# Transformer layer: causal multi-head attention plus top-2 mixture-of-experts feed-forward

A Trainium2 kernel in raw Bass, and a series of changes to it. Each change is traced through the code, then its result is given.

One list, `SCHED`, fixes the program: every engine walks it in the same order and emits only its own share of each part, and counting semaphores join the shares. Attention runs as 16 units of four heads in ten steps each; scores go to the two `sc` buffers, ScalarE takes the exponential, Pool or VectorE masks diagonal blocks, and `values` accumulate in `ov`. Transposes, projections, maxima and `down` products share three `aux` banks, which `aux_free` returns to TensorE by `aux_d` or `aux_a`. Normalised tokens are scattered to the DRAM buffer `xs`, cleared beforehand in 13 pieces of 768 rows whose last column names a spare destination, and expert blocks of 256 rows are loaded from it. Pool sends results to `ys` in 128-row chunks over six lanes, each with its own `returned` semaphore.

## The inputs

The reference program's inputs, by name, type and shape:

~~~text
L0_attn_x: float32 [4, 1024, 128]
L0_attn_w_qkv: float32 [128, 384]
L0_attn_w_proj: float32 [128, 128]
L0_attn_b_proj: float32 [128]
L0_ffn_Wg: float32 [8, 128]
L0_ffn_W1: float32 [8, 128, 512]
L0_ffn_b1: float32 [8, 512]
L0_ffn_W2: float32 [8, 512, 128]
L0_ffn_b2: float32 [8, 128]
~~~

## The kernel

This version passes the check below. Parts that the changes do not touch are left out, as marked.

~~~python
from contextlib import ExitStack
import concourse.bass as bass
import numpy as np
from concourse import mybir
F32 = mybir.dt.float32
F32R = mybir.dt.float32r
BF16 = mybir.dt.bfloat16
I32 = mybir.dt.int32
ACT = mybir.ActivationFunctionType
ALU = mybir.AluOpType
AX = mybir.AxisListType
B, T, C = 4, 1024, 128
TOK = B * T
P = 128
NT = TOK // P
TPB = T // P
H, D = 16, 8
HG = 4
G4 = H // HG
UNITS = B * G4
E, I = 8, 512
CH = I // P
W = 512
EPS = 1e-5
SCALE = float(D) ** -0.5
LOW = -3.0e38
MASKED = -1.0e30
BK = 256
TOPK = 2
NBLK = (TOPK * TOK - E) // BK + E
GB = 4
FILL = 384
SLOTS = NBLK * BK
XW = C + 1
SPARE = 6
BACK = TOPK * TOK + SPARE * P
THR = TOK // BK
VD = D + 1
VPAD = 32
K_ID, K_MASK, K_U, K_ONE = 0, P, P + W, 2 * P + W
K_RANK = 3 * P + W
K_THR = K_RANK + E
K_LOWER = K_THR + THR
K_BLK = K_LOWER + E * E
K_DEST = K_BLK + NBLK
CONSTS = K_DEST + TOPK * NT + SPARE
SUB = []
# ... lines 48 to 53 left out
NS = len(SUB)
COLS = [sum(x[2] for x in pieces) for c, pieces in SUB]
DIAG = [s for s, (c, pieces) in enumerate(SUB) if pieces[0][1] == P * pieces[0][0]]
SECOND = 3
MAXES = [[(0, 0, P, 0), (2, 0, 3 * P, 0)], [(3, 0, W, 0)], [(1, 0, 2 * P, 0), (5, W, 2 * P, 0)]] + \
        [[(i, 0, W, 1)] for i in range(4, TPB)] + [[(4, W, P, 0), (6, W, 3 * P, 0)], [(7, W, W, 0)]]
NM = HG * len(MAXES)
HALF_M = HG * 3
EARLY_M = 18
FFN_UNIT = list(range(3, UNITS - 1))
GROUP_OF = {u: f for f, u in enumerate(FFN_UNIT)}
NGRP = len(FFN_UNIT)
FIRST = [NBLK * f // NGRP for f in range(NGRP + 1)]
VG_TILES = [[TPB * b + t for t in x] for b in range(B) for x in ((0, 1, 2), (3, 4, 5), (6, 7))]
NORM_TILES = [range(0, 4), range(4, 8)] + [range(TPB * b, TPB * b + TPB) for b in range(1, B)]
PIECES = 13
SCATTERS = (1, 2)
VECTOR_NORMS = 3
BESIDE_M = 3
ROUTE = 12
def blocks_of(f):
    return range(FIRST[f], FIRST[f + 1])
def uses(f, i):
    return sum(FIRST[g + 1] - FIRST[g] > i for g in range(f + 1))
def user_before(f, i):
    for g in range(f - 1, -1, -1):
        if FIRST[g + 1] - FIRST[g] > i:
            return g, FIRST[g] + i
    return None
def sent(lane, f):
    return len(range(lane, BK // P * FIRST[f], SPARE))
def half_of(f, i):
    return [b for b in blocks_of(f) if (b - FIRST[f]) // 2 == i]
def maxima():
    return [("max", n, m) for n in range(UNITS) for m in range(NM)]
def with_negations(group):
    return list(group) + [("negate", x[1], int(x[2] == NM - 1)) for x in group if x[2] in (HALF_M - 1, NM - 1)]
def setup_parts():
    parts = [("stats", 0), ("stats", 1), ("weights",), ("norm", 0), ("norm", 1), ("warm", -1, -3, 11)]
    parts += [("xt", 0), ("warm", -1, -2, 3), ("xt", 1)]
    parts += [("qk", 0, j, c) for c in range(2) for j in range(2)]
    parts += [("relay", 0)] + [("fetch", e) for e in range(E)] + [("relay", 1)]
    parts += [("clear", i) for i in range(6)]
    parts += [("vg", 0), ("stats", 2), ("vg", 1), ("vg", 2), ("stats", 3), ("norm", 2), ("norm", 3)]
    parts.append(("warm", -1, 0, 28))
    early = maxima()[:EARLY_M]
    for i, x in enumerate(early):
        parts.extend(AHEAD.get(i, []))
        if i > 0:
            parts.append(("warm", -1, i, 2))
        parts.extend(with_negations([x]))
        if i + 1 == HALF_M + 1:
            parts.append(("rows", 0, 0))
    parts.extend(AHEAD[EARLY_M])
    return parts
AHEAD = {0: [("xt", 2)], 2: [("xt", 3)], 4: [("stats", 4), ("norm", 4), ("vg", 3)], 6: [("vg", 4)], 7: [("vg", 5)],
         8: [("xt", 4)], 10: [("xt", 5)], 12: [("vg", 6)], 13: [("vg", 7)], 14: [("vg", 8)], 16: [("xt", 6)],
         EARLY_M: [("xt", 7)]}
BESIDE = {
    (0, 0): [("vg", 9), ("vg", 10), ("relay", 2), ("w1", 0), ("clear", 6), ("clear", 7)],
    (0, 1): [("vg", 11), ("route", 0), ("route", 1), ("w1", 1), ("clear", 8), ("clear", 9)],
    (0, 2): [("route", 2), ("route", 3), ("w1", 2), ("w1_out", 0), ("clear", 10), ("clear", 11)],
    (0, 3): [("route", 4), ("gate",), ("w1", 3), ("w1_out", 1), ("clear", 12)],
    (0, 4): [("prefix",), ("w1_out", 2)],
    (0, 5): [("route", 5), ("route", 6), ("w1_out", 3)],
    (0, 6): [("route", 7), ("route", 8), ("route", 9), ("w1", 4)],
    (0, 7): [("route", 10), ("route", 11), ("w1", 5), ("w1_out", 4)],
    (0, 8): [("w1", 6), ("w1_out", 5)],
    (0, 9): [("w1", 7), ("w1_out", 6)],
    (1, 0): [("w1_out", 7), ("bias_out",)],
}
def row_phase(n, s, maxima):
    low, high = [x for x in maxima if x[2] % HG < 2], [x for x in maxima if x[2] % HG >= 2]
    first = [(low, 1), (high, 0)] if len(low) >= len(high) else [(high, 0), (low, 1)]
    parts = []
    for beside, half in first:
        parts += beside[:1] + [("scores", n, s, half)] + beside[1:]
    return parts
def counts(n):
    if n in GROUP_OF and GROUP_OF[n] > 0:
        rest = NM - BESIDE_M * len(blocks_of(GROUP_OF[n]))
        return [rest * (i + 1) // NS - rest * i // NS for i in range(NS)]
    first = [9, 9] if n == 0 else [5, 4]
    rest = 0 if n == UNITS - 1 else 27 - (BESIDE_M * len(blocks_of(0)) if n == FFN_UNIT[0] else 0)
    return first + [rest * (i + 1) // 8 - rest * i // 8 for i in range(8)]
def unit_parts(n, stream):
    parts, f, nf = [], GROUP_OF.get(n), GROUP_OF.get(n + 1)
    late_rows = []
    def take(count):
        group = with_negations([next(stream) for _ in range(count)])
        late_rows.extend(("rows",) + x[1:] for x in group if x[0] == "negate")
        return group
    def late_values():
        if n > 0:
            parts.extend([("values", n - 1, NS - 1), ("evacuate", n - 1, 1)])
# ... lines 149 to 153 left out
            if b - FIRST[f] == 1:
                late_values()
            parts.extend(take(BESIDE_M))
        if f + 1 < NGRP:
            parts.append(("load_up", f + 1))
    subs = [(b, u) for b in blocks_of(f) for u in range(BK // P)] if f is not None else []
    step_of = [4, 4, 5, 5, 6, 6] if f == 0 else list(range(2, 8)) if len(subs) == 6 else list(range(1, 9))
    for s in range(NS):
        due, late_rows[:] = list(late_rows), []
        group = take(counts(n)[s])
        parts.append(("step", n, s))
        only = [x for x in group if x[0] == "max"]
        parts.extend(row_phase(n, s, only[:4]))
# ... lines 167 to 189 left out
        if s == 7 and n % G4 == G4 - 1:
            parts.append(("columns", n // G4, 0))
        if s == NS - 1 and n == UNITS - 1:
            parts.append(("project", B - 1, 0))
        if (n, s) in ((2, 3), (2, 7)):
            parts.append(("load_up", 0) if s == 3 else ("load_down", 0))
        if f == 0 and s == 0:
            parts.append(("load_rows", 0))
        if f == 0 and s in (3, 5, 7, 8):
            parts.append(("reload", (3, 5, 7, 8).index(s)))
        if f == 0 and s in (2, 3):
            parts.append(("rows_in", 0, s - 2))
        if f == 0 and s == 3:
            for b in blocks_of(0):
                parts.append(("hidden", 0, b))
                parts.extend(take(BESIDE_M))
            parts.append(("load_up", 1))
        if s == (9 if f == 0 else 8) and f is not None and f + 1 < NGRP:
            parts.append(("load_down", f + 1))
        if nf and s == 6:
            parts.append(("load_rows", nf))
        if (n, s) == (SCATTERS[0] - 1, NS - 1):
            parts.extend(("scatter", t, k) for k in range(TOPK) for t in range(NT))
        if n == UNITS - 1 and s in (0, 2):
            parts.extend(("fetch_back", b) for b in range(B) if (b > 0) == (s > 0))
        if n == UNITS - 1 and s in (2, 4, 6, 8):
            b = (2, 4, 6, 8).index(s)
            parts.append(("combine", b))
            if b < B - 1:
                parts.append(("store", b, 0))
    parts.extend(late_rows)
    return parts
def aim(n, s):
    return 2900 if n in GROUP_OF else 3300 if n == UNITS - 1 else 4000
def array_use(part):
    what = part[0]
    if what == "scores":
        return COLS[part[2]] // 2
    if what == "values":
        return 4 * COLS[part[2]]
    if what == "max":
        return W // 4
    return {"turn": 1024, "xt": 1024, "columns": 1024, "rows_in": 1024, "project": 2048, "down": 2048, "rows": 256,
            "qk": 3 * W, "vg": 9 * (C + E), "hidden": 12 * BK}.get(what, 0)
def fill(parts):
    out = []
    for i, x in enumerate(parts):
        if x[0] != "step":
            out.append(x)
            continue
        end = next((j for j in range(i + 1, len(parts)) if parts[j][0] == "step" or parts[j][0] == "hidden"), len(parts))
        n, s = x[1:]
        short = aim(n, s) - sum(array_use(y) for y in parts[i:end])
        if short > 0:
            out.append(("warm", n, s, -(-short // FILL)))
    return out
def schedule():
    parts, stream = setup_parts(), iter(maxima()[EARLY_M:])
    for n in range(UNITS):
        parts += unit_parts(n, stream)
    n = UNITS - 1
    parts += [("store", B - 1, 0), ("values", n, NS - 1), ("warm", n, NS, 4), ("evacuate", n, 1), ("turn", n, 1),
              ("warm", n, NS + 1, 4), ("columns", B - 1, 1), ("warm", n, NS + 2, 3), ("project", B - 1, 1),
              ("store", B - 1, 1)]
    return fill(parts)
SCHED = schedule()
FREES = {"xt": "D", "qk": "D", "vg": "A", "max": "D", "prefix": "D", "rows": "A", "turn": "D", "columns": "A",
         "project": "D", "rows_in": "D", "down": "D"}
AUX = [x for x in SCHED if x[0] in FREES]
AUXI = {x: i for i, x in enumerate(AUX)}
NEXT_AUX = {x: next((y for y in SCHED[i:] if y[0] in FREES), None) for i, x in enumerate(SCHED) if x[0] == "warm"}
D_AFTER = {x: sum(FREES[y[0]] == "D" for y in AUX[:i + 1]) for i, x in enumerate(AUX)}
A_AFTER = {x: sum(FREES[y[0]] == "A" for y in AUX[:i + 1]) for i, x in enumerate(AUX)}
PAIRS = [x for x in SCHED if x[0] in ("scores", "hidden")]
PAIRI = {x: i for i, x in enumerate(PAIRS)}
HIGH = {x: i for i, x in enumerate(x for x in SCHED if x[0] in ("xt", "qk", "rows_in"))}
NORMS = {x: i for i, x in enumerate(x for x in SCHED if x[0] == "norm")}
STATS = {x: i for i, x in enumerate(x for x in SCHED if x[0] == "stats")}
XT = {x: i for i, x in enumerate(x for x in SCHED if x[0] == "xt")}
VALS = {x: i for i, x in enumerate(x for x in SCHED if x[0] == "values")}
EVAC = {x: i for i, x in enumerate(x for x in SCHED if x[0] == "evacuate")}
SELS = {x: i for i, x in enumerate(x for x in SCHED if x[0] == "scores" and x[2] in DIAG and x[1] not in SCATTERS)}
CLEARS = {x: i for i, x in enumerate(x for x in SCHED if x[0] == "scores" and x[2] in DIAG and x[1] in SCATTERS)}
TURNS = {x: i for i, x in enumerate(x for x in SCHED if x[0] == "turn")}
PROJ = {x: i for i, x in enumerate(x for x in SCHED if x[0] == "project")}
ROWS = {x: i for i, x in enumerate(x for x in SCHED if x[0] == "rows")}
RELAYS = [x for x in SCHED if x[0] == "relay"]
LAST_MAX = {(n, c): max(D_AFTER["max", n, m] for m in (range(HALF_M) if c == 0 else range(HALF_M, NM)))
            for n in range(UNITS) for c in range(2)}
def both(table, n, s):
    return max(table["scores", n, s, half] for half in range(2)) + 1
def norm_of(r):
    return next(i for i, tiles in enumerate(NORM_TILES) if 4 * r in tiles)
def relays(n):
    return 16 * (6 + 7 * (n // 3))
def wait(eng, sem, value):
    if value > 0:
        eng.wait_ge(sem, value)
def bcast(ap, n):
    return ap.unsqueeze(len(ap.shape)).to_broadcast([*ap.shape, n])
def mid(ap, n):
    return ap.unsqueeze(1).to_broadcast([ap.shape[0], n, ap.shape[1]])
def layer_kernel(nc, x, w_qkv, w_proj, b_proj, Wg, W1, b1, W2, b2, consts, out):
    ctx = ExitStack()
    with ctx:
        def sb(name, shape, dt=F32):
            return ctx.enter_context(nc.sbuf_tensor(name, shape, dt))
        def sem(name):
            return ctx.enter_context(nc.semaphore(name))
# ... lines 299 to 345 left out
        def gtile(i):
            return tmp[:, i * NT * E:(i + 1) * NT * E].rearrange("p (t e) -> p t e", e=E)
# ... lines 348 to 360 left out
        sc = [ctx.enter_context(nc.psum_tensor(f"sc{i}", [P, 2, W], F32)) for i in range(2)]
        aux = [ctx.enter_context(nc.psum_tensor(f"aux{i}", [P, W], F32)) for i in range(3)]
        ov = ctx.enter_context(nc.psum_tensor("ov", [P, W], F32))
        w1_scr = nc.dram_tensor("w1_scr", [E, P, 2 * I], F32, kind="Internal").ap()
        b1_scr = nc.dram_tensor("b1_scr", [P, E, CH], F32, kind="Internal").ap()
        b2_scr = nc.dram_tensor("b2_scr", [E, C], F32, kind="Internal").ap()
        xs = nc.dram_tensor("xs", [SLOTS, XW], F32, kind="Internal").ap()
        ys = nc.dram_tensor("ys", [BACK, C], F32, kind="Internal").ap()
# ... lines 369 to 392 left out
        block = ctx.enter_context(nc.Block())
        def bank(part):
            return aux[AUXI[part] % 3]
        def pair(part):
            return sc[PAIRI[part] % 2]
        @block.sync
        def _(sp):
# ... lines 400 to 410 left out
            for part in SCHED:
                what = part[0]
                if what == "relay":
# ... lines 414 to 417 left out
                    else:
                        sp.wait_ge(sc_ready, both(PAIRI, n - 3, NS - 1))
                    if n % G4 == 0:
                        sp.wait_ge(aux_d, D_AFTER["qk", n // G4, 1, 1])
# ... lines 422 to 436 left out
                    e = part[1]
                    sp.dma_start(w1_in[:, e, :], W1[e]).then_inc(w1_loaded, 16)
                elif what == "clear":
                    i = part[1]
                    sp.wait_ge(zrow_zero, 1)
                    sp.wait_ge(dest_set, 2)
                    sp.dma_start(xs.rearrange("(g p v) c -> g p v c", p=P, v=SPARE)[i], zrow).then_inc(xs_zero, 16)
                elif what == "rows":
                    n, c = part[1:]
                    sp.wait_ge(aux_a, A_AFTER[part])
                    sp.dma_start(qT[n % 3][3:P:4, W * c:W * c + W].bitcast(F32), mT[:, :].bitcast(F32)) \
                        .then_inc(rows_set[c], 16)
                elif what == "w1_out":
# ... lines 450 to 453 left out
                elif what == "reload":
                    b = part[1]
                    if b == 0:
                        sp.wait_ge(scattered, 16 * TOPK * NT)
                    sp.dma_start(res[:, TPB * b:TPB * b + TPB, :], x_v[:, b]).then_inc(reloaded[b], 16)
                elif what == "load_rows":
                    f = part[1]
                    if f == 0:
                        sp.wait_ge(scattered, 16 * TOPK * NT)
                    else:
                        sp.wait_ge(aux_ready, AUXI["rows_in", f - 1, 1] + 1)
                        sp.wait_ge(back_ready, f)
                    sp.dma_start(xsin[:, 0:2 * len(blocks_of(f)), :],
                                 xs[BK * FIRST[f]:BK * FIRST[f + 1]].rearrange("(t p) c -> p t c", p=P)) \
                        .then_inc(rows_loaded, 16)
                elif what == "load_up":
# ... lines 470 to 473 left out
                    for i, b in enumerate(blocks_of(f)):
                        if user_before(f, i):
                            sp.wait_ge(sc_ready, PAIRI[("hidden",) + user_before(f, i)] + 1)
                        experts[b] = sp.value_load(eb[0:1, b:b + 1], min_val=0, max_val=E - 1)
                        sp.dma_start(w1b[i][:, :, :].bitcast(F32).rearrange("p a i -> p (a i)"),
# ... lines 479 to 513 left out
        def _(pool):
# ... lines 515 to 522 left out
            for part in SCHED:
                what = part[0]
                if what == "stats":
                    i = part[1]
                    t = slice(NORM_TILES[i][0], NORM_TILES[i][-1] + 1)
                    pool.wait_ge(mv_ready, i + 1)
                    nc.gpsimd.tensor_scalar(veps[:, t], meanvar[:, t, 1], EPS, None, ALU.add).then_inc(pchain, 1)
                    chains += 1
                    pool.wait_ge(pchain, chains)
                    nc.gpsimd.tensor_tensor(rstd[:, t], veps[:, t], half_[:, 0:len(NORM_TILES[i])], ALU.pow) \
                        .then_inc(rstd_ready, 1)
                elif what == "norm" and part[1] >= VECTOR_NORMS:
                    i = part[1]
                    pool.wait_ge(rstd_ready, i + 1)
                    for t in NORM_TILES[i]:
                        last_ = nc.gpsimd.tensor_scalar(xn[:, t, :], xn[:, t, :], meanvar[:, t, 0:1], rstd[:, t:t + 1],
# ... lines 539 to 541 left out
                elif what == "weights":
                    pool.wait_ge(wh_done, 1)
                    nc.gpsimd.tensor_tensor(wl[:, :], wall[:, :], wh[:, :].bitcast(F32), ALU.subtract).then_inc(wl_done, 1)
                    pool.wait_ge(b_loaded, 32)
                    nc.gpsimd.tensor_tensor(b2s, b2s, bps, ALU.add).then_inc(b_summed, 1)
                    nc.gpsimd.memset(zrow[:, :, 0:C], 0.0).then_inc(zrow_zero, 1)
                    pool.wait_ge(c_loaded, 16)
                    nc.gpsimd.tensor_copy(zrow[:, :, C], spare).then_inc(dest_set, 1)
                    nc.gpsimd.tensor_copy(xrow[:, :, C], dest[0]).then_inc(dest_set, 1)
                elif what == "w1":
                    e = part[1]
                    pool.wait_ge(w1h_done, e + 1)
                    nc.gpsimd.tensor_tensor(w1b[e % GB][:, 1, :], w1_in[:, e, :], w1b[e % GB][:, 0, :].bitcast(F32),
                                            ALU.subtract).then_inc(w1l_done, 1)
                elif what == "scatter":
                    t, k = part[1:]
                    if (t, k) == (0, 0):
                        pool.wait_ge(slots_ready, 1)
                        for i, tiles in enumerate(NORM_TILES):
                            pool.wait_ge(xn_ready[i], len(tiles) // 4)
                        pool.wait_ge(xs_zero, 16 * PIECES)
                    if (t, k) == (0, 1):
                        pool.wait_ge(scattered, 16 * NT)
                        nc.gpsimd.tensor_copy(xrow[:, :, C], dest[1]).then_inc(dest_set, 1)
                        pool.wait_ge(dest_set, 3)
                    nc.gpsimd.indirect_dma_start(
                        out=xs[:, :], out_offset=bass.IndirectOffsetOnAxis(ap=posi[:, k, t:t + 1], axis=0),
                        in_=xrow[:, t, :], in_offset=None).then_inc(scattered, 16)
                elif part in SELS:
                    s, half = part[2:]
                    pool.wait_ge(sc_done, PAIRI[part] + 1)
                    for _, _, _, at in SUB[s][1]:
                        block_ = probs[:, s % 2, 2 * half:2 * half + 2, at:at + P]
# ... lines 575 to 577 left out
                elif what == "rows_in" and part[2] == 1:
                    f = part[1]
                    subs = BK // P * len(blocks_of(f))
                    pool.wait_ge(rows_loaded, 16 * (f + 1))
                    nc.gpsimd.tensor_copy(back[:, f % 2, 0:subs], xsin[:, 0:subs, C]).then_inc(back_ready, 1)
                elif what == "send":
                    f, b, u = part[1:]
                    i = BK // P * (b - FIRST[f]) + u
                    pool.wait_ge(back_ready, f + 1)
                    pool.wait_ge(aux_d, D_AFTER["down", f, b, u])
                    lane, turn_ = (BK // P * b + u) % SPARE, (BK // P * b + u) // SPARE
                    wait(pool, returned[lane], 16 * turn_)
                    nc.gpsimd.indirect_dma_start(
                        out=ys[:, :], out_offset=bass.IndirectOffsetOnAxis(ap=back[:, f % 2, i:i + 1], axis=0),
                        in_=ysb[:, i, :], in_offset=None).then_inc(returned[lane], 16)
        @block.scalar
        def _(act):
# ... lines 595 to 599 left out
            one = kT[0][:, 0:1].bitcast(F32)
            nc.scalar.copy(v[:, :], one.to_broadcast([P, NT * H * VD + VPAD])).then_inc(v_ones, 1)
            for part in SCHED:
                what = part[0]
# ... lines 604 to 609 left out
                elif what == "weights":
                    act.wait_ge(wall_ready, 1)
                    nc.scalar.copy(wh[:, :], wall[:, :]).then_inc(wh_done, 1)
                elif what == "xt":
                    r = part[1]
                    act.wait_ge(aux_ready, AUXI[part] + 1)
                    nc.scalar.copy(xh[:, W * r:W * r + W], bank(part)[:, :]).then_inc(high_done, 1)
                elif what == "qk":
                    b, j, c = part[1:]
                    act.wait_ge(aux_ready, AUXI[part] + 1)
                    if b > 0:
                        act.wait_ge(relayed[(G4 * b - 1) % 3], relays(G4 * b - 1))
                    nc.scalar.copy(kqh[:, j, W * c:W * c + W], bank(part)[:, :]).then_inc(high_done, 1)
                elif what == "vg":
                    tiles = VG_TILES[part[1]]
# ... lines 625 to 630 left out
                    nc.scalar.copy(dst[:, :, :, 0:D], src[:, :, 0:C].rearrange("p t (h d) -> p t h d", d=D))
                    nc.scalar.copy(logits[:, t0:t0 + m, :], src[:, :, C:C + E]).then_inc(aux_a, 1)
                elif what == "w1":
                    e = part[1]
# ... lines 635 to 642 left out
                elif what == "rows":
                    act.wait_ge(aux_ready, AUXI[part] + 1)
                    i = ROWS[part]
                    for c in range(2):
                        before = sum(1 for x, k in ROWS.items() if k < i and x[2] == c)
                        wait(act, rows_set[c], 16 * before)
                    nc.scalar.copy(mT[:, :].bitcast(F32R), bank(part)[:, 0:P]).then_inc(aux_a, 1)
                elif what == "scores":
                    n, s, half = part[1:]
                    cols = COLS[s]
                    act.wait_ge(sc_ready, PAIRI[part] + 1)
                    if s >= 2:
                        act.wait_ge(pv_done, VALS["values", n, s - 2] + 1)
                    elif n > 0:
                        act.wait_ge(pv_done, VALS["values", n - 1, NS - 2 + s] + 1)
                    nc.scalar.activation(probs[:, s % 2, 2 * half:2 * half + 2, 0:cols], pair(part)[:, :, 0:cols],
                                         ACT.Exp).then_inc(sc_done, 1)
                elif what == "hidden":
                    f, b = part[1:]
                    act.wait_ge(sc_ready, PAIRI[part] + 1)
                    i = b - FIRST[f]
                    act.wait_ge(down_loaded[i], 48 * uses(f, i))
# ... lines 665 to 668 left out
                    for ch in range(CH):
                        last_ = nc.scalar.activation(hid[:, i, ch, :],
                                                     pair(part)[:, ch // 2, BK * (ch % 2):BK * (ch % 2) + BK],
                                                     ACT.Gelu, bias=bias[i][:, ch:ch + 1])
                    last_.then_inc(sc_done, 1)
                elif what == "evacuate":
                    n, c = part[1:]
                    act.wait_ge(pv_done, VALS["values", n, SECOND - 1 if c == 0 else NS - 1] + 1)
                    if (n, c) == (0, 0):
                        act.wait_ge(b_summed, 1)
# ... lines 679 to 681 left out
                elif what == "rows_in":
# ... lines 683 to 685 left out
                    if f > 0:
                        act.wait_ge(sc_ready, PAIRI["hidden", f - 1, half_of(f - 1, i)[-1]] + 1)
                    nc.scalar.copy(xsh[:, W * i:W * i + cols], bank(part)[:, 0:cols]).then_inc(high_done, 1)
                elif what == "columns":
                    b, c = part[1:]
                    act.wait_ge(aux_ready, AUXI[part] + 1)
                    nc.scalar.copy(attnT[:, W * c:W * c + W], bank(part)[:, :]).then_inc(aux_a, 1)
        @block.tensor
        def _(pe):
            def aux_free(part):
                i = AUXI[part] - 3
                if i >= 0:
                    if FREES[AUX[i][0]] == "D":
                        pe.wait_ge(aux_d, D_AFTER[AUX[i]])
                    else:
                        pe.wait_ge(aux_a, A_AFTER[AUX[i]])
            def split_product(out_, wh_, wl_, mh, ml):
                nc.tensor.matmul(out_, wh_, mh, start=True, stop=False)
                nc.tensor.matmul(out_, wh_, ml, start=False, stop=False)
                return nc.tensor.matmul(out_, wl_, mh, start=False, stop=True)
            def split_tokens(dst, tok):
                nc.tensor.matmul(dst, xh[:, tok], wh[:, 2 * C:3 * C + E], start=True, stop=False)
                nc.tensor.matmul(dst, xh[:, tok], wl[:, 2 * C:3 * C + E], start=False, stop=False)
                return nc.tensor.matmul(dst, xl[:, tok], wh[:, 2 * C:3 * C + E], start=False, stop=True)
            pe.wait_ge(c_loaded, 16)
            pe.wait_ge(s_loaded, 32)
            nc.tensor.transpose(ov[:, 0:P], small, ident).then_inc(smallT_ready, 1)
            for part in SCHED:
                what = part[0]
# ... lines 715 to 722 left out
                elif what == "qk":
                    b, j, c = part[1:]
                    if b == 0:
                        pe.wait_ge(wl_done, 1)
                    pe.wait_ge(aux_d, D_AFTER["xt", 2 * b + c])
                    tok = slice(T * b + W * c, T * b + W * c + W)
                    split_product(bank(part)[:, :], wh[:, C * j:C * j + C], wl[:, C * j:C * j + C],
                                  xh[:, tok], xl[:, tok]).then_inc(aux_ready, 1)
                elif what == "vg":
                    for i, t in enumerate(VG_TILES[part[1]]):
                        tok = slice(P * t, P * t + P)
                        dst = bank(part)[:, (C + E) * i:(C + E) * (i + 1)]
                        if i == 0:
                            pe.wait_ge(aux_d, D_AFTER["xt", VG_TILES[part[1]][-1] // 4])
                        last_ = split_tokens(dst, tok)
                    last_.then_inc(aux_ready, 1)
# ... lines 739 to 753 left out
                elif what == "prefix":
                    pe.wait_ge(cnt_ready, 1)
                    nc.tensor.matmul(bank(part)[:, 0:E], causal, cnt8, start=True, stop=True)
                    nc.tensor.matmul(bank(part)[:, E:2 * E], ones, cnt8, start=True, stop=True).then_inc(aux_ready, 1)
                elif what == "scores":
                    n, s, half = part[1:]
                    wait(pe, sc_done, PAIRI[part] - 1)
                    if s in (0, SECOND):
                        pe.wait_ge(rows_set[s // SECOND], 16 * (n + 1))
                    for j, q, cols, at in SUB[s][1]:
                        for h in (2 * half, 2 * half + 1):
# ... lines 765 to 767 left out
                    last_.then_inc(sc_ready, 1)
                elif what == "values":
                    n, s = part[1:]
                    c, pieces = SUB[s]
                    if pieces[0][0] == 0 and ("evacuate", n - 1 + c, 1 - c) in EVAC:
                        pe.wait_ge(ot_evac, EVAC["evacuate", n - 1 + c, 1 - c] + 1)
                    if s in DIAG and n in SCATTERS:
                        pe.wait_ge(cleared, both(CLEARS, n, s))
                    elif s in DIAG:
                        pe.wait_ge(sel_done, both(SELS, n, s))
                    else:
                        pe.wait_ge(sc_done, both(PAIRI, n, s))
                    for j, q, cols, at in pieces:
                        for h in range(HG):
                            vat = H * VD * (TPB * (n // G4) + j) + VD * (HG * (n % G4) + h)
                            last_ = nc.tensor.matmul(ov[32 * h:32 * h + 32, W - cols:W], v[:, vat:vat + 32],
                                                     probs[:, s % 2, h, at:at + cols], start=(j == 0),
                                                     stop=(s in (SECOND - 1, NS - 1)))
                    last_.then_inc(pv_done, 1)
                elif what == "warm":
                    unit = NEXT_AUX[part]
                    if part[1] < 0:
                        src = kT[0] if part[2] < 0 else wh
                        if part[2] == -3:
                            pe.wait_ge(zeroed, 1)
                        for _ in range(part[3]):
                            nc.tensor.matmul(sc[1][:, 1, 0:FILL], src[:, 0:P], src[:, 0:FILL], start=True, stop=True)
                    elif unit:
                        aux_free(unit)
                        for _ in range(part[3]):
                            nc.tensor.matmul(bank(unit)[:, 0:FILL], wh[:, 0:P], wh[:, 0:FILL], start=True, stop=True)
                elif what == "turn":
                    n, c = part[1:]
                    pe.wait_ge(ot_evac, EVAC["evacuate", n, c] + 1)
                    for t in range(4):
                        last_ = nc.tensor.transpose(bank(part)[:, P * t:P * t + P], ot[:, c, P * t:P * t + P], ident)
                    last_.then_inc(aux_ready, 1)
# ... lines 805 to 827 left out
                elif what == "hidden":
                    f, b = part[1:]
                    wait(pe, sc_done, PAIRI[part] - 1)
                    i = b - FIRST[f]
                    pe.wait_ge(up_loaded[i], 16 * uses(f, i))
                    pe.wait_ge(aux_d, D_AFTER["rows_in", f, i // 2])
                    cols = slice(BK * i, BK * i + BK)
                    for ch in range(CH):
# ... lines 836 to 839 left out
                elif what == "down":
                    f, b, u = part[1:]
                    pe.wait_ge(sc_done, PAIRI["hidden", f, b] + 1)
                    i = b - FIRST[f]
                    pe.wait_ge(down_loaded[i], 48 * uses(f, i))
# ... lines 845 to 849 left out
        def _(dve):
            links = [0]
            def link(ins):
                links[0] += 1
                ins.then_inc(chain, 1)
                dve.wait_ge(chain, links[0])
            def best(top, rank, values_):
                link(nc.vector.reduce_max(top, values_, axis=AX.X))
                link(nc.vector.tensor_tensor(eq, values_, bcast(top, E), ALU.is_equal))
                link(nc.vector.tensor_tensor(eq, eq, mid(rank8, NT), ALU.mult))
                link(nc.vector.reduce_max(rank, eq, axis=AX.X))
            def route(step):
                pre, tot = cnts[:, 0:E], cnts[:, E:2 * E]
                if step == 0:
                    dve.wait_ge(aux_a, A_AFTER["vg", len(VG_TILES) - 1])
                    nc.vector.memset(scan[0], 0.0)
                    link(nc.vector.memset(scan[1], 0.0))
# ... lines 867 to 880 left out
                elif step == 5:
                    dve.wait_ge(aux_d, D_AFTER["prefix",])
                    link(nc.vector.tensor_tensor(pre, pre, cnt8, ALU.subtract))
                    link(nc.vector.tensor_tensor(nbc, bcast(tot, THR), mid(thr, E), ALU.is_gt))
# ... lines 885 to 910 left out
            def low_part(part, dst, high, cols):
                dve.wait_ge(high_done, HIGH[part] + 1)
                nc.vector.tensor_tensor(dst, bank(part)[:, 0:cols], high.bitcast(F32), ALU.subtract).then_inc(aux_d, 1)
# ... lines 914 to 927 left out
            for part in SCHED:
# ... lines 929 to 977 left out
                elif part in CLEARS:
                    s, half = part[2:]
                    dve.wait_ge(sc_done, PAIRI[part] + 1)
                    for _, _, _, at in SUB[s][1]:
                        block_ = probs[:, s % 2, 2 * half:2 * half + 2, at:at + P]
# ... lines 983 to 989 left out
                elif what == "prefix":
                    dve.wait_ge(aux_ready, AUXI[part] + 1)
                    nc.vector.tensor_copy(cnts, bank(part)[:, 0:2 * E]).then_inc(aux_d, 1)
                elif what == "turn":
                    n, c = part[1:]
                    src = bank(part)[:, :].rearrange("p (t h r) -> p t h r", h=HG, r=32)
                    dve.wait_ge(aux_ready, AUXI[part] + 1)
                    nc.vector.reciprocal(rden[:, :, :], src[:, :, :, D]).then_inc(rden_done, 1)
                    dve.wait_ge(rden_done, TURNS[part] + 1)
                    nc.vector.tensor_tensor(attn[:, 4 * c:4 * c + 4, n % G4], src[:, :, :, 0:D], bcast(rden[:, :, :], D),
# ... lines 1000 to 1022 left out
                elif what == "combine":
                    b = part[1]
                    dve.wait_ge(gathered[b], 16 * TOPK)
                    if b < B - 1:
                        dve.wait_ge(aux_d, D_AFTER["project", b, 1])
# ... lines 1028 to 1037 left out
_INS = ["L0_attn_x", "L0_attn_w_qkv", "L0_attn_w_proj", "L0_attn_b_proj", "L0_ffn_Wg", "L0_ffn_W1", "L0_ffn_b1",
        "L0_ffn_W2", "L0_ffn_b2"]
def shape_constants():
# ... lines 1041 to 1045 left out
    c[:, K_RANK:K_RANK + E] = np.arange(E, 0, -1)
    c[:, K_THR:K_THR + THR] = BK * np.arange(THR)
    c[:, K_LOWER:K_LOWER + E * E] = np.tril(np.ones((E, E)), -1).reshape(-1)
    c[:, K_BLK:K_BLK + NBLK] = np.arange(NBLK)
    for k in range(TOPK):
        c[:, K_DEST + NT * k:K_DEST + NT * k + NT] = TOPK * (P * np.arange(NT)[None, :] + np.arange(P)[:, None]) + k
    c[:, K_DEST + TOPK * NT:] = TOPK * TOK + np.arange(SPARE)[None, :] + SPARE * np.arange(P)[:, None]
    return c
def kernel(**inputs):
    import concourse.bacc as bacc
    from concourse.bass_utils import run_bass_kernel_spmd
    nc = bacc.Bacc("TRN2", target_bir_lowering=False, num_devices=1)
    arrays, args = {}, []
    for name in _INS:
        a = np.ascontiguousarray(inputs[name])
        arrays[f"in_{name}"] = a
        args.append(nc.dram_tensor(f"in_{name}", a.shape, mybir.dt.from_np(a.dtype), kind="ExternalInput").ap())
    arrays["shape_consts"] = shape_constants()
    args.append(nc.dram_tensor("shape_consts", (P, CONSTS), F32, kind="ExternalInput").ap())
    args.append(nc.dram_tensor("out_0", (B, T, C), F32, kind="ExternalOutput").ap())
    layer_kernel(nc, *args)
    r = run_bass_kernel_spmd(nc, [arrays], core_ids=[0])
    return r.results[0]["out_0"]
~~~

## The check

Each version is built for the chip and then run in the instruction-level simulator with its race detector on. The run must end, and the outputs must be finite and agree with the reference within bounds. A version can fail by a data race (a PSUM bank conflict among them), a semaphore race, a deadlock, NaN or inf, wrong values, a read of memory that it has not written, or a refusal by the build. The simulator fills memory that was never written with NaN and refuses most reads of bytes that still belong to an earlier tile.

## Change 1, to the kernel above

~~~diff
--- before.py
+++ after.py
@@ -786,16 +786,13 @@
                     last_.then_inc(pv_done, 1)
                 elif what == "warm":
                     unit = NEXT_AUX[part]
-                    if part[1] < 0:
+                    if unit:
+                        aux_free(unit)
                         src = kT[0] if part[2] < 0 else wh
                         if part[2] == -3:
                             pe.wait_ge(zeroed, 1)
                         for _ in range(part[3]):
-                            nc.tensor.matmul(sc[1][:, 1, 0:FILL], src[:, 0:P], src[:, 0:FILL], start=True, stop=True)
-                    elif unit:
-                        aux_free(unit)
-                        for _ in range(part[3]):
-                            nc.tensor.matmul(bank(unit)[:, 0:FILL], wh[:, 0:P], wh[:, 0:FILL], start=True, stop=True)
+                            nc.tensor.matmul(bank(unit)[:, 0:FILL], src[:, 0:P], src[:, 0:FILL], start=True, stop=True)
                 elif what == "turn":
                     n, c = part[1:]
                     pe.wait_ge(ot_evac, EVAC["evacuate", n, c] + 1)
@@ -1049,7 +1046,7 @@
     c[:, K_BLK:K_BLK + NBLK] = np.arange(NBLK)
     for k in range(TOPK):
         c[:, K_DEST + NT * k:K_DEST + NT * k + NT] = TOPK * (P * np.arange(NT)[None, :] + np.arange(P)[:, None]) + k
-    c[:, K_DEST + TOPK * NT:] = TOPK * TOK + np.arange(SPARE)[None, :] + SPARE * np.arange(P)[:, None]
+    c[:, K_DEST + TOPK * NT:] = TOPK * TOK + P * np.arange(SPARE)[None, :] + np.arange(P)[:, None]
     return c
 def kernel(**inputs):
     import concourse.bacc as bacc
~~~

The early warm-up matmuls now write the bank of the next `aux` unit after `aux_free(unit)` instead of `sc[1]`, and the spare destinations in `shape_constants` are renumbered from row-major to column-major. Two things are to be checked: whether each warm-up writes its `aux` bank only after the previous user's reader has finished, and whether padding rows sent concurrently under different `returned` lanes still get distinct `ys` rows.

`setup_parts` orders the first `AUX` units as `xt` 0 and 1, four `qk`, `vg` 0 to 2 and `xt` 2, indices 0 to 9, and `bank` takes them modulo 3. `("warm", -1, -3, 11)` and `("warm", -1, -2, 3)` name units 0 and 1, whose banks have no earlier user. `("warm", -1, 0, 28)` names `xt` 2 in `aux[0]`; `aux_free` finds index 6, `vg` 0, and waits for `aux_a` 1, posted on ScalarE's second copy out of that bank. Every later early warm-up stands directly before a `max` and waits for the unit three places back. No reader overlaps, and the unit then overwrites the dummy columns, since the Trainium skill's page on PSUM has matmul writes land in issue order.

Row 768g + 6p + v of `xs` now holds 8192 + 128v + p. Over residues r from 0 to 767 the map 128(r mod 6) + r // 6 is one-to-one. Lane l sends residues 128l to 128l + 127, so lanes share no destination; within a lane `wait(pool, returned[lane], 16 * turn_)` orders the sends.

Verdict: it passes the check.

Result: the version passed the check.

## Change 2, to the kernel above

~~~diff
--- before.py
+++ after.py
@@ -276,6 +276,8 @@
 RELAYS = [x for x in SCHED if x[0] == "relay"]
 LAST_MAX = {(n, c): max(D_AFTER["max", n, m] for m in (range(HALF_M) if c == 0 else range(HALF_M, NM)))
             for n in range(UNITS) for c in range(2)}
+PACED = {x: [y for y in SCHED[:i] if y[0] == "scores"][-1] for i, x in enumerate(SCHED)
+         if x[0] == "scatter" and any(y[0] == "scores" for y in SCHED[:i])}
 def both(table, n, s):
     return max(table["scores", n, s, half] for half in range(2)) + 1
 def norm_of(r):
@@ -440,7 +442,7 @@
                     i = part[1]
                     sp.wait_ge(zrow_zero, 1)
                     sp.wait_ge(dest_set, 2)
-                    sp.dma_start(xs.rearrange("(g p v) c -> g p v c", p=P, v=SPARE)[i], zrow).then_inc(xs_zero, 16)
+                    sp.dma_start(xs.rearrange("(g v p) c -> g p v c", p=P, v=SPARE)[i], zrow).then_inc(xs_zero, 16)
                 elif what == "rows":
                     n, c = part[1:]
                     sp.wait_ge(aux_a, A_AFTER[part])
@@ -555,6 +557,8 @@
                                             ALU.subtract).then_inc(w1l_done, 1)
                 elif what == "scatter":
                     t, k = part[1:]
+                    if part in PACED:
+                        pool.wait_ge(sc_done, PAIRI[PACED[part]] + 1)
                     if (t, k) == (0, 0):
                         pool.wait_ge(slots_ready, 1)
                         for i, tiles in enumerate(NORM_TILES):
~~~

The clearing DMA now lays `zrow` into `xs` in `(g v p)` order, and each scatter first waits on `sc_done` for the last scores before it in `SCHED`. Two things are to be checked: whether the `sc_done` value named by `PACED` is reachable without work queued behind it on Pool, and whether padding rows sent under different `returned` lanes have distinct destinations in `ys`.

All 64 scatters stand at the end of step (0, 9), so `PACED` names the later `scores` part of (0, 9). Ten steps of two halves make its `PAIRI` 19 and the wait 20. ScalarE alone posts `sc_done`, in queue order. Its exponential for (0, 9) waits on `pv_done` for `values` (0, 7). That product needs masks of unit 0 at step 7 or earlier, and those `scores` parts precede the scatters in `SCHED`, so Pool has already passed them. Units 1 and 2 are in `SCATTERS`, so their masks are not Pool's. Nothing behind the wait on Pool feeds it.

The clear now puts `spare[p, v]`, 8192 + 6p + v, into row 768g + 128v + p; 13 pieces of 768 rows are the 9984 rows of `xs`. Chunk 2b + u covers rows from 128(2b + u), so v equals its lane modulo `SPARE`. Lane l holds destinations 8192 + l + 6p, which differ from every other lane's modulo 6. Token rows lie below 8192, and `returned[lane]` keeps one send per lane under way.

Verdict: it passes the check.

Result: the version passed the check.

## Change 3, on top of change 2

~~~diff
--- before.py
+++ after.py
@@ -557,8 +557,6 @@
                                             ALU.subtract).then_inc(w1l_done, 1)
                 elif what == "scatter":
                     t, k = part[1:]
-                    if part in PACED:
-                        pool.wait_ge(sc_done, PAIRI[PACED[part]] + 1)
                     if (t, k) == (0, 0):
                         pool.wait_ge(slots_ready, 1)
                         for i, tiles in enumerate(NORM_TILES):
~~~

The Pool engine's wait on `sc_done` before each scatter is removed, while the `PACED` table and the `(g v p)` clearing order stay. Two things are to be checked: whether the remaining waits on `slots_ready`, `xn_ready`, `xs_zero` and `scattered` cover everything a scatter reads and overwrites, and whether the clearing DMAs still cover every row of `xs` with padding destinations that do not collide in `ys`.

A scatter reads `posi[:, k, t:t + 1]` and `xrow[:, t, :]` and overwrites rows of `xs`. Before the first one Pool waits for `slots_ready`, for `xn_ready[i]` of all five `NORM_TILES` groups and for `xs_zero` 16 * 13 = 208, the full total of the clears. SP issues a clear only after `dest_set` 2, so 208 also proves that `dest[0]` is in column C of `xrow`. Before k = 1, `pool.wait_ge(scattered, 16 * NT)` is 512, the total of the 32 scatters issued so far; only then does Pool replace column C, and `dest_set` 3 proves the copy. The removed line waited on `sc_done`, and no exponential writes `posi`, `xrow` or `xs`.

In `"(g v p) c -> g p v c"` piece i covers rows 768i + 128v + p, each of 768 rows once, and 13 pieces make 9984 = `SLOTS`. Such a row carries 8192 + 6p + v. A 128-row chunk has v equal to its lane, so destinations of two lanes differ modulo 6, and sends of one lane follow `returned[lane]`.

Verdict: it passes the check.

Result: the version passed the check.

## Change 4, on top of change 1

~~~diff
--- before.py
+++ after.py
@@ -68,6 +68,7 @@
 NORM_TILES = [range(0, 4), range(4, 8)] + [range(TPB * b, TPB * b + TPB) for b in range(1, B)]
 PIECES = 13
 SCATTERS = (1, 2)
+SCATTER_FROM, SCATTER_STEPS = 8, 24
 VECTOR_NORMS = 3
 BESIDE_M = 3
 ROUTE = 12
@@ -93,14 +94,11 @@
     parts += [("xt", 0), ("warm", -1, -2, 3), ("xt", 1)]
     parts += [("qk", 0, j, c) for c in range(2) for j in range(2)]
     parts += [("relay", 0)] + [("fetch", e) for e in range(E)] + [("relay", 1)]
-    parts += [("clear", i) for i in range(6)]
     parts += [("vg", 0), ("stats", 2), ("vg", 1), ("vg", 2), ("stats", 3), ("norm", 2), ("norm", 3)]
-    parts.append(("warm", -1, 0, 28))
+    parts.append(("warm", -1, 0, 6))
     early = maxima()[:EARLY_M]
     for i, x in enumerate(early):
         parts.extend(AHEAD.get(i, []))
-        if i > 0:
-            parts.append(("warm", -1, i, 2))
         parts.extend(with_negations([x]))
         if i + 1 == HALF_M + 1:
             parts.append(("rows", 0, 0))
@@ -108,16 +106,16 @@
     return parts
 AHEAD = {0: [("xt", 2)], 2: [("xt", 3)], 4: [("stats", 4), ("norm", 4), ("vg", 3)], 6: [("vg", 4)], 7: [("vg", 5)],
          8: [("xt", 4)], 10: [("xt", 5)], 12: [("vg", 6)], 13: [("vg", 7)], 14: [("vg", 8)], 16: [("xt", 6)],
-         EARLY_M: [("xt", 7)]}
+         EARLY_M: [("xt", 7), ("vg", 9), ("vg", 10), ("vg", 11)]}
 BESIDE = {
-    (0, 0): [("vg", 9), ("vg", 10), ("relay", 2), ("w1", 0), ("clear", 6), ("clear", 7)],
-    (0, 1): [("vg", 11), ("route", 0), ("route", 1), ("w1", 1), ("clear", 8), ("clear", 9)],
-    (0, 2): [("route", 2), ("route", 3), ("w1", 2), ("w1_out", 0), ("clear", 10), ("clear", 11)],
-    (0, 3): [("route", 4), ("gate",), ("w1", 3), ("w1_out", 1), ("clear", 12)],
-    (0, 4): [("prefix",), ("w1_out", 2)],
-    (0, 5): [("route", 5), ("route", 6), ("w1_out", 3)],
-    (0, 6): [("route", 7), ("route", 8), ("route", 9), ("w1", 4)],
-    (0, 7): [("route", 10), ("route", 11), ("w1", 5), ("w1_out", 4)],
+    (0, 0): [("relay", 2), ("w1", 0), ("clear", 0), ("clear", 1)],
+    (0, 1): [("route", 0), ("route", 1), ("w1", 1), ("clear", 2), ("clear", 3)],
+    (0, 2): [("route", 2), ("route", 3), ("w1", 2), ("w1_out", 0), ("clear", 4), ("clear", 5)],
+    (0, 3): [("route", 4), ("gate",), ("prefix",), ("w1", 3), ("w1_out", 1), ("clear", 6), ("clear", 7)],
+    (0, 4): [("route", 5), ("route", 6), ("w1_out", 2), ("clear", 8), ("clear", 9)],
+    (0, 5): [("route", 7), ("route", 8), ("w1_out", 3), ("clear", 10), ("clear", 11)],
+    (0, 6): [("route", 9), ("route", 10), ("w1", 4), ("clear", 12)],
+    (0, 7): [("route", 11), ("w1", 5), ("w1_out", 4)],
     (0, 8): [("w1", 6), ("w1_out", 5)],
     (0, 9): [("w1", 7), ("w1_out", 6)],
     (1, 0): [("w1_out", 7), ("bias_out",)],
@@ -157,7 +155,7 @@
         if f + 1 < NGRP:
             parts.append(("load_up", f + 1))
     subs = [(b, u) for b in blocks_of(f) for u in range(BK // P)] if f is not None else []
-    step_of = [4, 4, 5, 5, 6, 6] if f == 0 else list(range(2, 8)) if len(subs) == 6 else list(range(1, 9))
+    step_of = [6, 6, 7, 7, 8, 8] if f == 0 else list(range(2, 8)) if len(subs) == 6 else list(range(1, 9))
     for s in range(NS):
         due, late_rows[:] = list(late_rows), []
         group = take(counts(n)[s])
@@ -208,8 +206,9 @@
             parts.append(("load_down", f + 1))
         if nf and s == 6:
             parts.append(("load_rows", nf))
-        if (n, s) == (SCATTERS[0] - 1, NS - 1):
-            parts.extend(("scatter", t, k) for k in range(TOPK) for t in range(NT))
+        step = NS * n + s - SCATTER_FROM
+        if 0 <= step < SCATTER_STEPS:
+            parts.extend([("scatter", 0, 0)] * (TOPK * NT * (step + 1) // SCATTER_STEPS - TOPK * NT * step // SCATTER_STEPS))
         if n == UNITS - 1 and s in (0, 2):
             parts.extend(("fetch_back", b) for b in range(B) if (b > 0) == (s > 0))
         if n == UNITS - 1 and s in (2, 4, 6, 8):
@@ -220,6 +219,8 @@
     parts.extend(late_rows)
     return parts
 def aim(n, s):
+    if (n, s) == (0, 0):
+        return 0
     return 2900 if n in GROUP_OF else 3300 if n == UNITS - 1 else 4000
 def array_use(part):
     what = part[0]
@@ -251,7 +252,9 @@
     parts += [("store", B - 1, 0), ("values", n, NS - 1), ("warm", n, NS, 4), ("evacuate", n, 1), ("turn", n, 1),
               ("warm", n, NS + 1, 4), ("columns", B - 1, 1), ("warm", n, NS + 2, 3), ("project", B - 1, 1),
               ("store", B - 1, 1)]
-    return fill(parts)
+    parts = fill(parts)
+    scatters = iter([(t, k) for k in range(TOPK) for t in range(NT)])
+    return [("scatter",) + next(scatters) if x[0] == "scatter" else x for x in parts]
 SCHED = schedule()
 FREES = {"xt": "D", "qk": "D", "vg": "A", "max": "D", "prefix": "D", "rows": "A", "turn": "D", "columns": "A",
          "project": "D", "rows_in": "D", "down": "D"}
@@ -276,6 +279,8 @@
 RELAYS = [x for x in SCHED if x[0] == "relay"]
 LAST_MAX = {(n, c): max(D_AFTER["max", n, m] for m in (range(HALF_M) if c == 0 else range(HALF_M, NM)))
             for n in range(UNITS) for c in range(2)}
+PACED = {x: [y for y in SCHED[:i] if y[0] == "scores"][-1] for i, x in enumerate(SCHED)
+         if x[0] == "scatter" and any(y[0] == "scores" for y in SCHED[:i])}
 def both(table, n, s):
     return max(table["scores", n, s, half] for half in range(2)) + 1
 def norm_of(r):
@@ -440,7 +445,7 @@
                     i = part[1]
                     sp.wait_ge(zrow_zero, 1)
                     sp.wait_ge(dest_set, 2)
-                    sp.dma_start(xs.rearrange("(g p v) c -> g p v c", p=P, v=SPARE)[i], zrow).then_inc(xs_zero, 16)
+                    sp.dma_start(xs.rearrange("(g v p) c -> g p v c", p=P, v=SPARE)[i], zrow).then_inc(xs_zero, 16)
                 elif what == "rows":
                     n, c = part[1:]
                     sp.wait_ge(aux_a, A_AFTER[part])
@@ -555,6 +560,8 @@
                                             ALU.subtract).then_inc(w1l_done, 1)
                 elif what == "scatter":
                     t, k = part[1:]
+                    if part in PACED:
+                        pool.wait_ge(sc_done, PAIRI[PACED[part]] + 1)
                     if (t, k) == (0, 0):
                         pool.wait_ge(slots_ready, 1)
                         for i, tiles in enumerate(NORM_TILES):
~~~

Clears, gate work and routing are rescheduled, some warm-ups go, clearing uses `(g v p)` order, and scatters are spread over 24 steps, each paced on `sc_done`. Two things are to be checked: whether scores that pace the last scatters can finish while SP's `load_rows` waits on `scattered`, and whether Pool's scatter waits can be met without `values` that need `sel_done` from masks queued behind them.

`step` runs from 0 to 23 over (0, 8) to (3, 1), so SP meets `load_rows` 0 at (3, 0) with scatters still to come, paced by `scores` (3, 0) and (3, 1). TensorE asks `rows_set` only at steps 0 and 3: for (3, 0) it is 64, the `rows` of units 0 to 3. `counts(2)` takes 27 of unit 3's 36 maxima inside unit 2, past m = 11, so `rows` (3, 0) is on SP before `load_rows`. The loaded rows are first used by `rows_in` at (3, 2), after the last scatter.

The exponentials of (3, 0) and (3, 1) need `values` (2, 8) and (2, 9), and unit 2 is in `SCATTERS`, so any mask there is VectorE's, posted to `cleared`. The same holds for the scatters of (1, 2) to (2, 9), which need `values` of units 1 and 2. Scatters of (0, 8) to (1, 1) need `values` (0, 6) to (0, 9), whose masks Pool meets earlier in `SCHED`. Masks of (3, 0) and (3, 1) serve no exponential before (3, 2).

All 13 clears lie in (0, 0) to (0, 6), and `xs` row r now names 8192 + r mod 768: 128 consecutive rows per lane.

Verdict: it passes the check.

Result: the version passed the check.

## Change 5, on top of change 1

~~~diff
--- before.py
+++ after.py
@@ -786,8 +786,7 @@
                     last_.then_inc(pv_done, 1)
                 elif what == "warm":
                     unit = NEXT_AUX[part]
-                    if unit:
-                        aux_free(unit)
+                    if part[1] < 0:
                         src = kT[0] if part[2] < 0 else wh
                         if part[2] == -3:
                             pe.wait_ge(zeroed, 1)
~~~

The warm-up branch is now taken only when `part[1] < 0`, runs without `aux_free(unit)`, still writes `bank(unit)`, and leaves later warm-ups with no instructions. Two things are to be checked: whether the reader of each `aux` bank's previous contents has finished before an early warm-up writes it, and whether `NEXT_AUX` gives every early warm-up a bank whose next unit overwrites the dummy product.

The `AUX` order is `xt` 0 and 1, four `qk`, `vg` 0 to 2, `xt` 2, so `vg` 0 has index 6 and `xt` 2 index 9; both use `aux[0]`. For `("warm", -1, 0, 28)` `NEXT_AUX` gives `xt` 2, and with `part[2]` equal to 0 the branch has no wait left. ScalarE reads `vg` 0 out of `aux[0]` with two copies, and `aux_a` 1 on the second is what reports them. Units 7 and 8, in front of the warm-up on TensorE, take the banks of `qk` units, which `aux_d` frees; that says nothing of ScalarE's later `vg` copies.

TensorE therefore writes columns 0 to 383 of `aux[0]`, all partitions, unordered against ScalarE's copy of `src[:, :, 0:C]` from that bank. The Trainium skill's page on PSUM says two engines on one bank and quadrant collide and nothing arbitrates. The dummy product can also replace `vg` 0's values before they are copied.

The second place holds: `xt` 2 later overwrites the dummy columns. The two warm-ups before it use banks without an earlier user, so the race is met here first.

Verdict: it fails with a data race.

Result: the version failed with a data race.

~~~text
PsumBankConflict: PSUM bank conflict (core 0): Activation READ(aux0) and the earlier PE WRITE(aux0) both use PSUM bank 4, partitions 0-31, and nothing orders them: the earlier instruction is PE instruction #87 and engine Activation is only synchronized with PE instructions through #44. Two engines may not access one 2048-byte PSUM bank within the same 32-partition quadrant at the same time, reads included and whether or not their bytes overlap (here partitions 0-127 on PE and 0-127 on Activation): the bank is one single-ported RAM per partition and the hardware does not arbitrate. On trn2 the NEFF runs to completion and NRT reports TRAINIUM_NC_ERROR_TYPE_PSUM_COLLISION (NRT_EXEC_COMPLETED_WITH_ERR, code 1004), a colliding read can return corrupted data and a colliding Activation or DVE write is mostly dropped; measured for every pairing of a PE write, an Activation read or write and a DVE read or write in one block, clean across quadrants and across banks. Order the two with a semaphore wait, or put them on different banks. (neuron-cc's scheduler fences such pairs, in a pass concourse does not run; Tile serializes the accesses to each PSUM bank.)
[cut]
~~~

## Change 6, on top of change 4

~~~diff
--- before.py
+++ after.py
@@ -67,11 +67,14 @@
 VG_TILES = [[TPB * b + t for t in x] for b in range(B) for x in ((0, 1, 2), (3, 4, 5), (6, 7))]
 NORM_TILES = [range(0, 4), range(4, 8)] + [range(TPB * b, TPB * b + TPB) for b in range(1, B)]
 PIECES = 13
-SCATTERS = (1, 2)
-SCATTER_FROM, SCATTER_STEPS = 8, 24
+CLEAR_FROM, CLEAR_UNTIL = (1, 0), (3, SECOND)
+SCATTER_FROM, SCATTER_STEPS = 9, 20
+UNDER_WAY = 2
 VECTOR_NORMS = 3
 BESIDE_M = 3
 ROUTE = 12
+def scatters_in(n, s):
+    return CLEAR_FROM <= (n, s) < CLEAR_UNTIL
 def blocks_of(f):
     return range(FIRST[f], FIRST[f + 1])
 def uses(f, i):
@@ -155,7 +158,7 @@
         if f + 1 < NGRP:
             parts.append(("load_up", f + 1))
     subs = [(b, u) for b in blocks_of(f) for u in range(BK // P)] if f is not None else []
-    step_of = [6, 6, 7, 7, 8, 8] if f == 0 else list(range(2, 8)) if len(subs) == 6 else list(range(1, 9))
+    step_of = [7, 7, 8, 8, 9, 9] if f == 0 else list(range(2, 8)) if len(subs) == 6 else list(range(1, 9))
     for s in range(NS):
         due, late_rows[:] = list(late_rows), []
         group = take(counts(n)[s])
@@ -191,13 +194,13 @@
             parts.append(("project", B - 1, 0))
         if (n, s) in ((2, 3), (2, 7)):
             parts.append(("load_up", 0) if s == 3 else ("load_down", 0))
-        if f == 0 and s == 0:
+        if f == 0 and s == 3:
             parts.append(("load_rows", 0))
         if f == 0 and s in (3, 5, 7, 8):
             parts.append(("reload", (3, 5, 7, 8).index(s)))
-        if f == 0 and s in (2, 3):
-            parts.append(("rows_in", 0, s - 2))
-        if f == 0 and s == 3:
+        if f == 0 and s in (5, 6):
+            parts.append(("rows_in", 0, s - 5))
+        if f == 0 and s == 6:
             for b in blocks_of(0):
                 parts.append(("hidden", 0, b))
                 parts.extend(take(BESIDE_M))
@@ -271,8 +274,8 @@
 XT = {x: i for i, x in enumerate(x for x in SCHED if x[0] == "xt")}
 VALS = {x: i for i, x in enumerate(x for x in SCHED if x[0] == "values")}
 EVAC = {x: i for i, x in enumerate(x for x in SCHED if x[0] == "evacuate")}
-SELS = {x: i for i, x in enumerate(x for x in SCHED if x[0] == "scores" and x[2] in DIAG and x[1] not in SCATTERS)}
-CLEARS = {x: i for i, x in enumerate(x for x in SCHED if x[0] == "scores" and x[2] in DIAG and x[1] in SCATTERS)}
+SELS = {x: i for i, x in enumerate(x for x in SCHED if x[0] == "scores" and x[2] in DIAG and not scatters_in(*x[1:3]))}
+CLEARS = {x: i for i, x in enumerate(x for x in SCHED if x[0] == "scores" and x[2] in DIAG and scatters_in(*x[1:3]))}
 TURNS = {x: i for i, x in enumerate(x for x in SCHED if x[0] == "turn")}
 PROJ = {x: i for i, x in enumerate(x for x in SCHED if x[0] == "project")}
 ROWS = {x: i for i, x in enumerate(x for x in SCHED if x[0] == "rows")}
@@ -571,6 +574,8 @@
                         pool.wait_ge(scattered, 16 * NT)
                         nc.gpsimd.tensor_copy(xrow[:, :, C], dest[1]).then_inc(dest_set, 1)
                         pool.wait_ge(dest_set, 3)
+                    if NT * k + t >= UNDER_WAY:
+                        pool.wait_ge(scattered, 16 * (NT * k + t - UNDER_WAY + 1))
                     nc.gpsimd.indirect_dma_start(
                         out=xs[:, :], out_offset=bass.IndirectOffsetOnAxis(ap=posi[:, k, t:t + 1], axis=0),
                         in_=xrow[:, t, :], in_offset=None).then_inc(scattered, 16)
@@ -778,7 +783,7 @@
                     c, pieces = SUB[s]
                     if pieces[0][0] == 0 and ("evacuate", n - 1 + c, 1 - c) in EVAC:
                         pe.wait_ge(ot_evac, EVAC["evacuate", n - 1 + c, 1 - c] + 1)
-                    if s in DIAG and n in SCATTERS:
+                    if s in DIAG and scatters_in(n, s):
                         pe.wait_ge(cleared, both(CLEARS, n, s))
                     elif s in DIAG:
                         pe.wait_ge(sel_done, both(SELS, n, s))
~~~

Scatters move to 20 steps and wait on `scattered` so that at most `UNDER_WAY` are in flight, masking follows `scatters_in`, and the first expert group runs later. Two things are to be checked: whether each new wait on `scattered` has one definite meaning given the increments still in flight, and whether `down` in the unit's last steps stays ordered against `load_down` and the next group's `hidden`.

`NS` is 10, so `SCATTER_FROM` 9 makes `step` 0 the end of (0, 9), which receives 64 // 20 = 3 scatters, m = 0, 1 and 2. The first two start without the new wait, and each adds 16 to the same `scattered`. Scatter 2 then meets `pool.wait_ge(scattered, 16 * (NT * k + t - UNDER_WAY + 1))`, which is 16, while 32 increments are outstanding.

The Trainium skill's page on DMA says that a transfer's engines finish independently, so with two transfers sharing a semaphore a count of 16 does not tell which has landed. The wait can be met by scatter 0, by scatter 1 or by a mixture, which is a semaphore race. Each following wait has the same form, 16(m - 1) with 16m issued; only at m = 32 and m = 33 has the wait for 512 already settled it. These waits guard no bytes: column C of `xrow` changes only after 512 with 32 issued, and `load_rows` waits for all 1024.

The `down` parts lie in steps 7 to 9 of unit 3, and the ambiguous wait already stands at the end of unit 0.

Verdict: it fails with a semaphore race.

Result: the version failed with a semaphore race.

~~~text
SemaphoreRace: Pool (I-1730) waits for semaphore $139 scattered >= 16, which can be met by Pool (I-1722) (incremented it to 16) and also by Pool (I-1726) (incremented it to 32): on hardware the wait may pass after either.
~~~
